# A change to a kernel

A Trainium2 kernel in raw Bass. Each change is traced through the code before it is run; then its result is given, and at the end why.

## The inputs

From the reference program:

~~~python
kernel_name = 'mk_cond_resid_d4_seqx_r2_4bebe5'
~~~

The reference program's inputs, by name, type and shape:

~~~text
x: float32 [32, 128, 2048]
cond_128: float32 [32, 128]
fside_S_0: float32 [128]
L0_cond_W0: float32 [128, 128]
L0_cond_b0: float32 [128]
L0_cond_W1: float32 [128, 128]
L0_cond_b1: float32 [128]
L0_cond_W2: float32 [128, 8]
L0_cond_b2: float32 [8]
L0_cond_weight: float32 [8, 128, 128, 1]
L0_cond_bias_k: float32 [8, 128]
L1_cond_weight: float32 [128, 32, 9]
L1_cond_c_weight: float32 [128, 128]
L2_cond_W0: float32 [128, 128]
L2_cond_b0: float32 [128]
L2_cond_W1: float32 [128, 128]
L2_cond_b1: float32 [128]
L2_cond_W2: float32 [128, 8]
L2_cond_b2: float32 [8]
L2_cond_weight: float32 [8, 128, 128, 1]
L2_cond_bias_k: float32 [8, 128]
L3_cond_W0: float32 [128, 128]
L3_cond_b0: float32 [128]
L3_cond_W1: float32 [128, 128]
L3_cond_b1: float32 [128]
L3_cond_W2: float32 [128, 8]
L3_cond_b2: float32 [8]
L3_cond_weight: float32 [8, 128, 128, 1]
L3_cond_bias_k: float32 [8, 128]
~~~

## The kernel

This version passes the check below. Parts that the changes do not touch are left out, as marked.

~~~python
from contextlib import ExitStack
import concourse.bass as bass
from concourse import mybir
F32 = mybir.dt.float32
F32R = mybir.dt.float32r
ALU = mybir.AluOpType
ACT = mybir.ActivationFunctionType
AX_X = mybir.AxisListType.X
P = 128
B = 32
L = 2048
K = 8
PH = 4
G = 4
CG = P // G
T = L // PH
TAPS = 9
SHIFTS = 3
NL = 3
OG = 16
NOG = P // OG
# ... lines 22 to 37 stand in the diff
        self.known = isinstance(i, int)
        self.u = BODY * i + r if self.known else None
    def has(self, lead):
        return not self.known or 0 <= self.u + lead < UNITS
    def is_first(self, lead, unit=0):
        return self.known and self.u + lead == unit
    def quarter(self, lead):
        return (self.r + lead) % PH
    def side(self, lead):
        return (self.r + lead) % 2
    def pair_side(self, lead):
        return (self.r + lead) // PH % 2
    def count(self, per, lead, extra=0):
        return self.i * (BODY * per) + (per * (self.r + lead) + extra)
    def uses(self, per, lead, extra=0):
        return self.i * (BODY // 2 * per) + (per * ((self.r + lead) // 2) + extra)
    def pairs(self, per, lead, extra=0):
        return self.i * (BODY // PH * per) + (per * ((self.r + lead) // PH) + extra)
# ... lines 56 to 61 stand in the diff
    with eng.Fori(LOOP_FROM // BODY, (LOOP_TO + 1) // BODY) as i:
        for r in range(BODY):
# ... lines 64 to 71 stand in the diff
        def sem(name):
            return ctx.enter_context(nc.semaphore(name))
        def two(name, shape, dt=F32):
            return [sb(f"{name}{j}", shape, dt) for j in range(2)]
        x_sb = two("x_sb", [P, PAIR, T])
        x_hi = two("x_hi", [P, PAIR, T], F32R)
        x_lo = two("x_lo", [P, PAIR, T], F32R)
        x1_chan = two("x1_chan", [P, PAIR, T])
        x1_poly = two("x1_poly", [P, G, PAIR, T])
        x1_hi = two("x1_hi", [P, PAIR, T + 2], F32R)
        x1_lo = two("x1_lo", [P, PAIR, T + 2], F32R)
        x2_poly = two("x2_poly", [P, PAIR, T])
        x2_chan = two("x2_chan", [P, PH, PAIR, T])
        x2_hi = two("x2_hi", [P, PAIR, T], F32R)
        x2_lo = two("x2_lo", [P, PAIR, T], F32R)
        y_sb = two("y_sb", [P, PAIR, T])
# ... lines 88 to 90 left out
        m_lo = two("m_lo", [P, PAIR, P], F32R)
        cur = two("cur", [P, COLS])
        a0_all = sb("a0_all", [P, B, P])
        m_all = sb("m_all", [P, B, P])
        conv_hi = sb("conv_hi", [P, G, SHIFTS, P], F32R)
        conv_lo = sb("conv_lo", [P, G, SHIFTS, P], F32R)
        c0_all = sb("c0_all", [P, B + PAIR])
        c2_all = sb("c2_all", [P, B])
# ... lines 99 to 121 stand in the diff
        lsub = sb("lsub", [B, NL, K])
        lexp = sb("lexp", [B, NL, K])
# ... lines 124 to 143 stand in the diff
            return ctx.enter_context(nc.psum_tensor(name, [P, PAIR, 512], F32))
        l0_ps = banks("l0_ps")
        cv_ps = banks("cv_ps")
# ... lines 147 to 153 stand in the diff
        remap1 = [sem(f"remap1_{j}") for j in range(2)]
# ... lines 155 to 161 stand in the diff
        mix_out = sem("mix_out")
        bias_out = sem("bias_out")
        m_made = sem("m_made")
        m_out = sem("m_out")
        e_out = sem("e_out")
        zero_cols = sem("zero_cols")
        zero_consts = sem("zero_consts")
        conv_split = sem("conv_split")
        cur_set = sem("cur_set")
        a0_split = sem("a0_split")
        m_split = sem("m_split")
        x_hi_done = sem("x_hi_done")
        x_lo_done = sem("x_lo_done")
        l0_done = sem("l0_done")
        x1_out = sem("x1_out")
        x1_hi_done = sem("x1_hi_done")
        x1_lo_done = sem("x1_lo_done")
        conv_done = sem("conv_done")
        x2_out = sem("x2_out")
        x2_hi_done = sem("x2_hi_done")
        x2_lo_done = sem("x2_lo_done")
# ... lines 183 to 188 stand in the diff
            def load(s):
                wait(sp, x_lo_done, s.count(1, X_LOAD, -1))
# ... lines 191 to 220 stand in the diff
                    for p in range(PH):
                        sp.dma_start(x2_chan[s.pair_side(CONV)][CG * g:CG * (g + 1), p],
                                     x2_poly[j][CG * p:CG * (p + 1)]).then_inc(remap2[j], DMA)
            run_steps(sp, step, FIRST + 1)
            for j in range(2):
# ... lines 226 to 296 stand in the diff
                    for n, (w, a) in enumerate(((a0_hi, x_hi), (a0_lo, x_hi), (a0_hi, x_lo))):
                        mm = pe.matmul(l0_ps[:, k, 0:T], w[m][:, k, :], a[j][:, k, :], start=(n == 0), stop=(n == 2))
                    mm.then_inc(l0_done, 1)
            def convolve(s):
                pe.wait_ge(x1_lo_done, s.count(1, CONV, 1))
# ... lines 302 to 307 stand in the diff
                    n = 0
                    for sh in range(SHIFTS):
                        for w, a in ((conv_hi, x1_hi), (conv_lo, x1_hi), (conv_hi, x1_lo)):
                            mm = pe.matmul(cv_ps[:, k, 0:T], w[:, g, sh, :], a[j][:, k, sh:sh + T],
                                           start=(n == 0), stop=(n == 3 * SHIFTS - 1))
                            n += 1
                    mm.then_inc(conv_done, 1)
            def output(s):
                pe.wait_ge(x2_lo_done, s.count(1, OUTPUT, 1))
                if s.quarter(OUTPUT) == 0:
                    pe.wait_ge(m_split, s.pairs(2, OUTPUT, 2))
                j, m = s.side(OUTPUT), s.pair_side(OUTPUT)
                for k in range(PAIR):
                    wait(pe, y_out, s.count(2, OUTPUT, k - 1))
                    for n, (w, a) in enumerate(((m_hi, x2_hi), (m_lo, x2_hi), (m_hi, x2_lo))):
                        mm = pe.matmul(y_ps[:, k, 0:T], w[m][:, k, :], a[j][:, k, :], start=(n == 0), stop=(n == 2))
                    mm.then_inc(y_done, 1)
            def step(s):
                if s.has(LAYER0):
                    layer0(s)
                if s.has(CONV):
# ... lines 329 to 352 stand in the diff
                    act.wait_ge(cur_set, s.pairs(3, 0, 3 * 3))
                if s.has(LAYER0):
                    j = s.side(LAYER0)
                    wait(act, remap1[j], s.uses(ROWS_DMA, LAYER0))
                    if s.quarter(LAYER0) == 0:
                        wait(act, x1_lo_done, s.count(1, LAYER0, -PH))
                    if s.is_first(LAYER0, PH):
                        act.wait_ge(conv_split, 2)
                        act.wait_ge(mix_made, NL * NOG)
                    for k in range(PAIR):
                        act.wait_ge(l0_done, s.count(2, LAYER0, k + 1))
                        col = C_C0 + PAIR * (((s.r % PH) + LAYER0) // PH - 1) + k
                        nc.scalar.activation(x1_chan[j][:, k, :], l0_ps[:, k, 0:T], ACT.Identity,
                                             bias=c[:, col:col + 1]).then_inc(x1_out, 1)
# ... lines 367 to 373 left out
                if s.has(CONV):
                    j = s.side(CONV)
                    wait(act, remap2[j], s.uses(ROWS_DMA, CONV))
                    if s.quarter(CONV) == 0:
                        wait(act, x2_lo_done, s.count(1, CONV, -PH))
                    if s.is_first(CONV):
                        act.wait_ge(m_made, B // PAIR)
                    for k in range(PAIR):
                        act.wait_ge(conv_done, s.count(2, CONV, k + 1))
                        col = C_D + G * k + s.quarter(CONV)
                        nc.scalar.activation(x2_poly[j][:, k, :], cv_ps[:, k, 0:T], ACT.Identity,
                                             bias=c[:, col:col + 1]).then_inc(x2_out, 1)
                if s.has(OUTPUT):
                    j = s.side(OUTPUT)
                    wait(act, stored[j], s.uses(DMA, OUTPUT))
                    for k in range(PAIR):
                        act.wait_ge(y_done, s.count(2, OUTPUT, k + 1))
# ... lines 391 to 409 stand in the diff
                to = cur[s.pair_side(0)]
                base = s.pairs(PAIR, 0)
                for table, col, ahead, width, per in ((c0_all, C_C0, PAIR, 2 * PAIR, 1), (d_all, C_D, 0, PAIR, G),
                                                      (e_all, C_E, -2 * PAIR, 2 * PAIR, 1)):
                    lo, hi = 0, width
                    if s.known:
                        lo, hi = max(0, -(base + ahead)), min(width, B - (base + ahead))
                    if lo >= hi:
                        nc.gpsimd.memset(to[:, col:col + 1], 0.0).then_inc(cur_set, 1)
                        continue
                    src = table[:, bass.ds(base + (ahead + lo), hi - lo)]
                    dst = to[:, col + per * lo:col + per * hi]
                    if per > 1:
# ... lines 423 to 428 stand in the diff
                if s.known and s.u + PH > LAST:
                    return
                if s.is_first(0):
                    pool.wait_ge(e_out, B // PAIR)
                if not s.known:
                    pool.wait_ge(x1_out, s.count(2, LAYER0, 0))
                    pool.wait_ge(x2_out, s.count(2, CONV, 0))
                    pool.wait_ge(y_out, s.count(2, OUTPUT, 0))
                else:
                    for done, lead in ((x1_out, LAYER0), (x2_out, CONV), (y_out, OUTPUT)):
                        wait(pool, done, 2 * min(s.u + lead, UNITS))
                set_cur(ahead)
            set_cur(Step(-1, 0))
            run_steps(pool, step, -BODY)
        @block.vector
        def _(dve):
# ... lines 445 to 492 stand in the diff
                wait(dve, l0_done, s.count(2, X_SPLIT, -2))
                nc.vector.tensor_copy(x_hi[j][:], x_sb[j][:]).then_inc(x_hi_done, 1)
                dve.wait_ge(x_hi_done, s.count(1, X_SPLIT, 1))
                nc.vector.tensor_tensor(x_lo[j][:], x_sb[j][:], x_hi[j][:].bitcast(F32),
                                        ALU.subtract).then_inc(x_lo_done, 1)
            def split_weights(s, lead, every, hi, lo, done, reader):
                m = s.pair_side(lead)
                src = every[:, bass.ds(s.pairs(PAIR, lead), PAIR), :]
                wait(dve, reader, s.count(2, lead, -2 * PH))
                nc.vector.tensor_scalar(hi[m][:], src, 1.0, None, ALU.mult).then_inc(done, 1)
                dve.wait_ge(done, s.pairs(2, lead, 1))
                nc.vector.tensor_tensor(lo[m][:], src, hi[m][:].bitcast(F32), ALU.subtract).then_inc(done, 1)
            def step(s):
                if s.has(X1_SPLIT):
# ... lines 507 to 512 left out
                    dve.wait_ge(x1_hi_done, s.count(1, X1_SPLIT, 1))
                    nc.vector.tensor_tensor(x1_lo[j][:, :, 1:T + 1], x1_poly[m][:, g],
                                            x1_hi[j][:, :, 1:T + 1].bitcast(F32), ALU.subtract).then_inc(x1_lo_done, 1)
# ... lines 516 to 520 left out
                if s.has(X2_SPLIT):
                    j, m, p = s.side(X2_SPLIT), s.pair_side(X2_SPLIT), s.quarter(X2_SPLIT)
                    if p == 0:
                        if s.is_first(X2_SPLIT):
                            dve.wait_ge(m_out, B // PAIR)
                        split_weights(s, X2_SPLIT, m_all, m_hi, m_lo, m_split, y_done)
                        for h in range(2):
                            dve.wait_ge(remap2[h], s.uses(ROWS_DMA, X2_SPLIT, 2 * ROWS_DMA))
                    dve.wait_ge(x2_hi_done, s.count(1, X2_SPLIT, 1))
# ... lines 530 to 597 stand in the diff
    from concourse.bass_utils import run_bass_kernel_spmd
    a = {n: np.asarray(v) for n, v in inputs.items()}
    layers = ("L0", "L2", "L3")
    def stack(name, axis):
        return np.stack([a[f"{n}_cond_{name}"] for n in layers], axis=axis)
    taps = a["L1_cond_weight"].reshape(G, CG, CG, TAPS)
    conv = np.zeros((PH, CG, G, SHIFTS, PH, CG), np.float32)
# ... lines 605 to 608 left out
                if 0 <= k < TAPS:
                    conv[q, :, :, s, p, :] = taps[:, :, :, k].transpose(2, 0, 1)
    def by_phase(m):
        m = m.reshape(m.shape[0], G, 1, CG)
        return np.broadcast_to(m, (m.shape[0], G, PH, CG)).reshape(m.shape[0], G, P)
    def by_columns(m):
        return m.reshape(K, NOG, OG, P).transpose(0, 2, 1, 3).reshape(K * OG, NOG, P)
# ... lines 616 to 631 stand in the diff
    for name in _INS:
        v = np.ascontiguousarray(laid[name])
        arrays[f"in_{name}_dram"] = v
        args.append(nc.dram_tensor(f"in_{name}_dram", v.shape, mybir.dt.from_np(v.dtype), kind="ExternalInput").ap())
    args.append(nc.dram_tensor("out_dram", (B, P, PH, T), F32, kind="ExternalOutput").ap())
    cond_resid_kernel(nc, *args)
    got = run_bass_kernel_spmd(nc, [arrays], core_ids=[0]).results[0]["out_dram"]
    return np.ascontiguousarray(got.transpose(0, 1, 3, 2)).reshape(B, P, L)
~~~

## The check

Each version is built for the chip and then run in the instruction-level simulator with its race detector on. The run must end, and the outputs must be finite and agree with the reference within bounds. A version can fail by a data race, a semaphore race, a deadlock, NaN or inf, wrong values, a read of memory that it has not written, or a refusal by the build. The simulator fills memory that was never written with NaN and refuses most reads of bytes that still belong to an earlier tile.

## Change 1, to the kernel above

~~~diff
--- before.py
+++ after.py
@@ -22,16 +22,16 @@
 DMA = 16
 PAIR = 2
 UNITS = B // PAIR * PH
-X_LOAD, X_SPLIT, LAYER0, X1_SPLIT, CONV, X2_SPLIT, OUTPUT, STORE = 7, 6, 5, 1, 0, -5, -6, -7
+X_LOAD, X_SPLIT, LAYER0, X1_SPLIT, CONV, X2_SPLIT, OUTPUT, STORE = 8, 7, 6, 1, 0, -5, -6, -7
 FIRST, LAST = -X_LOAD, UNITS - 1 - STORE
 BODY = 8
 LOOP_FROM, LOOP_TO = 2 * BODY, UNITS - BODY - 1
 C_C0, C_D, C_E = 0, 4, 12
 COLS = 16
-ERF_P = [-2.72614225801306e-10, 2.77068142495902e-08, -2.10102402082508e-06, -5.69250639462346e-05,
-         -7.34990630326855e-04, -2.95459980854025e-03, -1.60960333262415e-02]
-ERF_Q = [-1.45660718464996e-05, -2.13374055278905e-04, -1.68282697438203e-03, -7.37332916720468e-03,
-         -1.42647390514189e-02]
+N_COND, N_W0, N_B0, N_B1 = 0, B, B + NL * P, B + NL * P + NL
+N_W1 = N_B1 + NL
+N_W2 = N_W1 + NL * P
+NET_COLS = N_W2 + NL * K
 class Step:
     def __init__(self, i, r):
         self.i, self.r = i, r
@@ -56,6 +56,14 @@
 def wait(eng, semaphore, value):
     if not isinstance(value, int) or value > 0:
         eng.wait_ge(semaphore, value)
+def share(s, total, first, end):
+    if not s.known or not first <= s.u < end:
+        return range(0)
+    return range(total * (s.u - first) // (end - first), total * (s.u + 1 - first) // (end - first))
+def mixes_of(s):
+    return [NOG + n for n in share(s, (NL - 1) * NOG, -LAYER0, -LAYER0 // 2)]
+def pairs_of(s):
+    return share(s, B // PAIR, -LAYER0 // 2, 0)
 def run_steps(eng, body, first=FIRST):
     for u in range(first, LOOP_FROM):
         body(Step(u // BODY, u % BODY))
@@ -64,8 +72,7 @@
             body(Step(i, r))
     for u in range(LOOP_TO + 1, LAST + 1):
         body(Step(u // BODY, u % BODY))
-def cond_resid_kernel(nc, x, cond_t, w0, w1, w2, b0, b1, b2, mix, bias0, bias2, bias3, conv, c_weight,
-                      fside, eye, mask, out):
+def cond_resid_kernel(nc, x, net, rows, consts, mix, bias, conv, c_weight, out):
     with ExitStack() as ctx:
         def sb(name, shape, dt=F32):
             return ctx.enter_context(nc.sbuf_tensor(name, shape, dt))
@@ -99,23 +106,12 @@
         c3_all = sb("c3_all", [P, B])
         d_all = sb("d_all", [P, B, G])
         e_all = sb("e_all", [P, B])
-        eye_sb = sb("eye_sb", [P, P])
-        cond_sb = sb("cond_sb", [P, B])
-        w2_sb = sb("w2_sb", [P, NL, K])
-        b0_sb = sb("b0_sb", [P, NL])
-        b1_sb = sb("b1_sb", [P, NL])
-        b2_sb = sb("b2_sb", [1, NL * K])
-        mask_sb = sb("mask_sb", [P, OG])
-        bias0_sb = sb("bias0_sb", [K, P])
-        bias2_sb = sb("bias2_sb", [K, P])
-        bias3_sb = sb("bias3_sb", [K, P])
-        fside_sb = sb("fside_sb", [1, G, P])
+        consts_sb = sb("consts_sb", [P, P + OG])
+        eye_sb, mask_sb = consts_sb[:, 0:P], consts_sb[:, P:P + OG]
+        rows_sb = sb("rows_sb", [1, NL * K + G * P])
+        b2_row, fside_row = rows_sb[:, 0:NL * K], rows_sb[:, NL * K:].rearrange("p (g m) -> p g m", g=G)
+        bias_sb = sb("bias_sb", [K, NL, P])
         ones_sb = sb("ones_sb", [1, B])
-        pre = sb("pre", [P, NL, B])
-        arg = sb("arg", [P, NL, B])
-        sq = sb("sq", [P, NL, B])
-        num = sb("num", [P, NL, B])
-        den = sb("den", [P, NL, B])
         hid0 = sb("hid0", [P, NL, B])
         hid1 = sb("hid1", [P, NL, B])
         lmax = sb("lmax", [B, NL])
@@ -124,20 +120,31 @@
         lsum = sb("lsum", [B, NL])
         linv = sb("linv", [B, NL])
         att = sb("att", [B, NL, K, OG])
+        att_hi = sb("att_hi", [P, NL, B], F32R)
+        att_lo = sb("att_lo", [P, NL, B])
         att_t = sb("att_t", [K, NL, B])
         def part(buf, pattern, at, size):
             return buf[:].rearrange(pattern)[:, at:at + size]
         late = (x1_poly[1], "p g b t -> p (g b t)")
         conv_f = part(*late, 0, G * SHIFTS * P).rearrange("p (g s m) -> p g s m", g=G, s=SHIFTS)
         cw_sb = part(*late, 1536, G * P).rearrange("p (g m) -> p g m", g=G)
-        spread = part(*late, 2048, NL * B * OG).rearrange("p (n b o) -> p n b o", n=NL, b=B)
-        last = (y_sb[0], "p b t -> p (b t)")
-        mix0_sb = part(*last, 0, NOG * P).rearrange("p (g m) -> p g m", g=NOG)
-        last = (y_sb[1], "p b t -> p (b t)")
-        w0_sb = part(*last, 0, NL * P).rearrange("p (n m) -> p n m", n=NL)
-        w1_sb = part(*last, NL * P, NL * P).rearrange("p (n m) -> p n m", n=NL)
-        mix23_sb = [part(buf, "p b t -> p (b t)", 0, NOG * P).rearrange("p (g m) -> p g m", g=NOG)
-                    for buf in x2_poly]
+        def halves(hi, lo, at):
+            return [b[:, at:at + B * OG].rearrange("p (b o) -> p b o", b=B) for b in (hi, lo)]
+        flat = "p b t -> p (b t)"
+        spare = [buf[1][:].rearrange(flat) for buf in (x1_hi, x1_lo)]
+        after_a0 = [buf[0][:].rearrange(flat) for buf in (x1_hi, x1_lo)]
+        spread = [halves(*spare, 0), halves(*spare, B * OG), halves(*after_a0, 0)]
+        def by_og(buf):
+            return part(buf, flat, 0, NOG * P).rearrange("p (g m) -> p g m", g=NOG)
+        mix_f = [by_og(y_sb[0]), by_og(x2_poly[0]), by_og(x2_poly[1])]
+        mix_parts = [(by_og(x1_hi[0]), by_og(x1_lo[0])), (by_og(x2_hi[0]), by_og(x2_lo[0])),
+                     (by_og(x2_hi[1]), by_og(x2_lo[1]))]
+        net_sb = part(y_sb[1], flat, 0, NET_COLS)
+        cond_sb = net_sb[:, N_COND:N_COND + B]
+        w0_sb = net_sb[:, N_W0:N_W0 + NL * P].rearrange("p (n m) -> p n m", n=NL)
+        w1_sb = net_sb[:, N_W1:N_W1 + NL * P].rearrange("p (n m) -> p n m", n=NL)
+        w2_sb = net_sb[:, N_W2:N_W2 + NL * K].rearrange("p (n k) -> p n k", n=NL)
+        b0_sb, b1_sb = net_sb[:, N_B0:N_B0 + NL], net_sb[:, N_B1:N_B1 + NL]
         a23_all = [buf[:].rearrange("p q b t -> p (q b t)").rearrange("p (n m) -> p n m", n=B)
                    for buf in x2_chan]
         def banks(name):
@@ -147,7 +154,9 @@
         y_ps = banks("y_ps")
         mix_ps = banks("mix_ps")
         net_loaded = sem("net_loaded")
-        mix_loaded = sem("mix_loaded")
+        net2_loaded = sem("net2_loaded")
+        consts_loaded = sem("consts_loaded")
+        mix_loaded = [sem(f"mix_loaded{n}") for n in range(NL)]
         bias_loaded = sem("bias_loaded")
         conv_loaded = sem("conv_loaded")
         x_loaded = [sem(f"x_loaded{j}") for j in range(2)]
@@ -155,7 +164,16 @@
         remap2 = [sem(f"remap2_{j}") for j in range(2)]
         stored = [sem(f"stored{j}") for j in range(2)]
         ones_set = sem("ones_set")
-        setup_step = sem("setup_step")
+        chain = sem("chain")
+        pool_chain = sem("pool_chain")
+        gelus = sem("gelus")
+        logits_less_max = sem("logits_less_max")
+        att_ready = sem("att_ready")
+        att_split = sem("att_split")
+        att_t_ready = sem("att_t_ready")
+        spread_hi = [sem(f"spread_hi{n}") for n in range(NL)]
+        spread_lo = [sem(f"spread_lo{n}") for n in range(NL)]
+        mix_split = [sem(f"mix_split{n}") for n in range(NL)]
         setup_pe = sem("setup_pe")
         exp_done = sem("exp_done")
         mix_made = sem("mix_made")
@@ -183,6 +201,8 @@
         y_done = sem("y_done")
         y_out = sem("y_out")
         ROWS_DMA = 4 * DMA
+        prep_ps = [mix_ps[:, 0, :], mix_ps[:, 1, :], cv_ps[:, 0, :], cv_ps[:, 1, :]]
+        RING = len(prep_ps)
         block = ctx.enter_context(nc.Block())
         @block.sync
         def _(sp):
@@ -191,30 +211,30 @@
                 sp.dma_start(x_sb[s.side(X_LOAD)][:],
                              x[bass.ds(s.pairs(PAIR, X_LOAD), PAIR), :, s.quarter(X_LOAD), :].rearrange(
                                  "b c t -> c b t")).then_inc(x_loaded[s.side(X_LOAD)], DMA)
-            for dst, src in ((cond_sb[:], cond_t), (w0_sb, w0), (b0_sb[:], b0), (w1_sb, w1), (b1_sb[:], b1),
-                             (w2_sb[:], w2), (b2_sb[:], b2)):
-                sp.dma_start(dst, src).then_inc(net_loaded, DMA)
-            for dst, src in ((eye_sb[:], eye), (mask_sb[:], mask), (mix0_sb, mix[:, 0]), (mix23_sb[0], mix[:, 1]),
-                             (mix23_sb[1], mix[:, 2])):
-                sp.dma_start(dst, src).then_inc(mix_loaded, DMA)
-            load(Step(-1, 1))
-            for dst, src in ((bias0_sb[:], bias0), (bias2_sb[:], bias2), (bias3_sb[:], bias3), (cw_sb, c_weight),
-                             (fside_sb[:], fside)):
-                sp.dma_start(dst, src).then_inc(bias_loaded, DMA)
+            sp.dma_start(net_sb[:, :N_W1], net[:, :N_W1]).then_inc(net_loaded, DMA)
+            sp.dma_start(net_sb[:, N_W1:], net[:, N_W1:]).then_inc(net2_loaded, DMA)
+            sp.dma_start(rows_sb[:], rows).then_inc(net2_loaded, DMA)
+            sp.dma_start(consts_sb[:], consts).then_inc(consts_loaded, DMA)
+            sp.dma_start(mix_f[0], mix[:, 0]).then_inc(mix_loaded[0], DMA)
+            load(Step(-1, 0))
+            sp.dma_start(bias_sb[:], bias).then_inc(bias_loaded, DMA)
+            sp.dma_start(cw_sb, c_weight).then_inc(bias_loaded, DMA)
+            for n in range(1, NL):
+                sp.dma_start(mix_f[n], mix[:, n]).then_inc(mix_loaded[n], DMA)
             sp.dma_start(conv_f, conv).then_inc(conv_loaded, DMA)
             def step(s):
                 if s.has(X_LOAD):
                     load(s)
-                if s.has(STORE):
-                    wait(sp, y_out, s.count(2, STORE, 2))
-                    sp.dma_start(out[bass.ds(s.pairs(PAIR, STORE), PAIR), :, s.quarter(STORE), :].rearrange(
-                        "b c t -> c b t"), y_sb[s.side(STORE)][:]).then_inc(stored[s.side(STORE)], DMA)
                 if s.has(LAYER0):
                     q, j = s.quarter(LAYER0), s.side(LAYER0)
                     wait(sp, x1_out, s.count(2, LAYER0, 2))
                     for g in range(G):
                         sp.dma_start(x1_poly[s.pair_side(LAYER0)][CG * q:CG * (q + 1), g],
                                      x1_chan[j][CG * g:CG * (g + 1)]).then_inc(remap1[j], DMA)
+                if s.has(STORE):
+                    wait(sp, y_out, s.count(2, STORE, 2))
+                    sp.dma_start(out[bass.ds(s.pairs(PAIR, STORE), PAIR), :, s.quarter(STORE), :].rearrange(
+                        "b c t -> c b t"), y_sb[s.side(STORE)][:]).then_inc(stored[s.side(STORE)], DMA)
                 if s.has(CONV):
                     g, j = s.quarter(CONV), s.side(CONV)
                     wait(sp, x2_out, s.count(2, CONV, 2))
@@ -226,71 +246,81 @@
                 sp.wait_ge(stored[j], DMA * (UNITS // 2))
         @block.tensor
         def _(pe):
-            pe.wait_ge(net_loaded, 7 * DMA)
+            pe.wait_ge(net_loaded, DMA)
             for n in range(NL):
-                mm = pe.matmul(y_ps[:, 0, B * n:B * (n + 1)], w0_sb[:, n, :], cond_sb[:], start=True, stop=True)
-            mm.then_inc(setup_pe, 1)
-            pe.wait_ge(setup_step, HID0)
+                pe.matmul(y_ps[:, 0, B * n:B * (n + 1)], w0_sb[:, n, :], cond_sb, start=True,
+                          stop=True).then_inc(setup_pe, 1)
+            pe.wait_ge(net2_loaded, 2 * DMA)
             for n in range(NL):
-                mm = pe.matmul(y_ps[:, 1, B * n:B * (n + 1)], w1_sb[:, n, :], hid0[:, n, :], start=True, stop=True)
-            mm.then_inc(setup_pe, 1)
+                pe.wait_ge(gelus, n + 1)
+                pe.matmul(y_ps[:, 1, B * n:B * (n + 1)], w1_sb[:, n, :], hid0[:, n, :], start=True,
+                          stop=True).then_inc(setup_pe, 1)
             logits = y_ps[0:B, 0, 128:128 + NL * K]
             pe.wait_ge(ones_set, 1)
-            pe.matmul(logits, ones_sb[:], b2_sb[:], start=True, stop=False, skip_group_check=True)
-            pe.wait_ge(setup_step, HID1)
+            pe.matmul(logits, ones_sb[:], b2_row, start=True, stop=False, skip_group_check=True)
             for n in range(NL):
+                pe.wait_ge(gelus, NL + n + 1)
                 mm = pe.matmul(logits[:, K * n:K * (n + 1)], hid1[:, n, :], w2_sb[:, n, :], start=False, stop=True,
                                skip_group_check=True)
             mm.then_inc(setup_pe, 1)
-            pe.wait_ge(mix_loaded, 5 * DMA)
-            pe.wait_ge(setup_step, ATT)
+            pe.wait_ge(consts_loaded, DMA)
+            pe.wait_ge(att_ready, 1)
             for n in range(NL):
-                pe.matmul(cv_ps[:, 0, B * n:B * (n + 1)], att[:, n].rearrange("b k o -> b (k o)"), eye_sb[0:B, 0:B],
-                          start=True, stop=True)
+                mm = pe.matmul(l0_ps[:, 0, B * n:B * (n + 1)], att[:, n].rearrange("b k o -> b (k o)"),
+                               eye_sb[0:B, 0:B], start=True, stop=True)
+            mm.then_inc(setup_pe, 1)
             for n in range(NL):
-                mm = pe.matmul(cv_ps[0:K, 1, B * n:B * (n + 1)], att[:, n, :, 0], eye_sb[0:B, 0:B], start=True,
+                mm = pe.matmul(l0_ps[0:K, 1, B * n:B * (n + 1)], att[:, n, :, 0], eye_sb[0:B, 0:B], start=True,
                                stop=True)
             mm.then_inc(setup_pe, 1)
-            def mixture(layer):
-                pe.wait_ge(setup_step, SPREAD[layer])
-                w = mix0_sb if layer == 0 else mix23_sb[layer - 1]
-                for o in range(NOG):
-                    n = NOG * layer + o
-                    wait(pe, mix_out, n - 1)
-                    pe.matmul(mix_ps[:, n % 2, :], w[:, o, :], spread[:, layer].rearrange("p b o -> p (b o)"),
-                              start=True, stop=True).then_inc(mix_made, 1)
-            def pair_products(first, end):
-                pe.wait_ge(mix_out, NL * NOG)
-                pe.wait_ge(bias_out, 4)
-                for m in range(first, end):
-                    wait(pe, m_out, m - 1)
-                    wait(pe, e_out, m - 1)
-                    ps = mix_ps[:, m % 2, :]
-                    for k in range(PAIR):
-                        n = PAIR * m + k
-                        pe.matmul(ps[:, P * k:P * (k + 1)], a23_all[0][:, n, :], a23_all[1][:, n, :],
-                                  start=True, stop=True)
-                        mm = pe.matmul(ps[:, PAIR * P + k:PAIR * P + k + 1], a23_all[1][:, n, :], c2_all[:, n:n + 1],
-                                       start=True, stop=True)
-                    mm.then_inc(m_made, 1)
+            def mixture(n):
+                layer, o = n // NOG, n % NOG
+                if o == 0:
+                    pe.wait_ge(mix_split[layer], 2)
+                    pe.wait_ge(spread_hi[layer], 1)
+                    pe.wait_ge(spread_lo[layer], 1)
+                wait(pe, mix_out, n + 1 - RING)
+                (w_hi, w_lo), (a_hi, a_lo) = mix_parts[layer], spread[layer]
+                for k, (w, a) in enumerate(((w_hi, a_hi), (w_lo, a_hi), (w_hi, a_lo))):
+                    mm = pe.matmul(prep_ps[n % RING], w[:, o, :], a.rearrange("p b o -> p (b o)"), start=(k == 0),
+                                   stop=(k == 2))
+                mm.then_inc(mix_made, 1)
+            def pair_product(m):
+                if m == 0:
+                    pe.wait_ge(mix_out, NL * NOG)
+                    pe.wait_ge(bias_out, 4)
+                wait(pe, m_out, m + 1 - RING)
+                wait(pe, e_out, m + 1 - RING)
+                ps = prep_ps[m % RING]
+                for k in range(PAIR):
+                    n = PAIR * m + k
+                    pe.matmul(ps[:, P * k:P * (k + 1)], a23_all[0][:, n, :], a23_all[1][:, n, :],
+                              start=True, stop=True)
+                    mm = pe.matmul(ps[:, PAIR * P + k:PAIR * P + k + 1], a23_all[1][:, n, :], c2_all[:, n:n + 1],
+                                   start=True, stop=True)
+                mm.then_inc(m_made, 1)
             def biases():
-                pe.wait_ge(bias_loaded, 5 * DMA)
+                pe.wait_ge(bias_loaded, 2 * DMA)
                 for g in range(G):
-                    pe.matmul(y_ps[:, 1, 128 + B * g:128 + B * (g + 1)], cw_sb[:, g, :], cond_sb[:], start=True,
+                    pe.matmul(y_ps[:, 1, 128 + B * g:128 + B * (g + 1)], cw_sb[:, g, :], cond_sb, start=True,
                               stop=False)
-                    pe.matmul(y_ps[:, 1, 128 + B * g:128 + B * (g + 1)], fside_sb[:, g, :], ones_sb[:],
+                    pe.matmul(y_ps[:, 1, 128 + B * g:128 + B * (g + 1)], fside_row[:, g, :], ones_sb[:],
                               start=False, stop=True)
-                pe.wait_ge(setup_step, ATT_T)
-                for n, b in enumerate((bias0_sb, bias2_sb, bias3_sb)):
-                    mm = pe.matmul(y_ps[:, 0, 256 + B * n:256 + B * (n + 1)], b[:], att_t[:, n, :], start=True,
-                                   stop=True)
+                pe.wait_ge(att_t_ready, 1)
+                for n in range(NL):
+                    mm = pe.matmul(y_ps[:, 0, 256 + B * n:256 + B * (n + 1)], bias_sb[:, n, :], att_t[:, n, :],
+                                   start=True, stop=True)
                 mm.then_inc(setup_pe, 1)
-            mixture(0)
+            for n in range(NOG):
+                mixture(n)
             biases()
             def layer0(s):
                 pe.wait_ge(x_lo_done, s.count(1, LAYER0, 1))
                 if s.quarter(LAYER0) == 0:
                     pe.wait_ge(a0_split, s.pairs(2, LAYER0, 2))
+                if s.is_first(LAYER0):
+                    pe.wait_ge(att_split, 2)
+                    pe.wait_ge(att_t_ready, 1)
                 j, m = s.side(LAYER0), s.pair_side(LAYER0)
                 for k in range(PAIR):
                     wait(pe, x1_out, s.count(2, LAYER0, k - 1))
@@ -302,6 +332,8 @@
                 if s.is_first(CONV):
                     pe.wait_ge(conv_split, 2)
                     pe.wait_ge(zero_cols, 4)
+                    pe.wait_ge(m_out, B // PAIR)
+                    pe.wait_ge(e_out, B // PAIR)
                 j, g = s.side(CONV), s.quarter(CONV)
                 for k in range(PAIR):
                     wait(pe, x2_out, s.count(2, CONV, k - 1))
@@ -329,24 +361,23 @@
                     convolve(s)
                 if s.has(OUTPUT):
                     output(s)
-                if s.is_first(LAYER0, 0):
-                    mixture(1)
-                if s.is_first(LAYER0, 1):
-                    mixture(2)
-                if s.is_first(LAYER0, 2):
-                    pair_products(0, B // PAIR // 2)
-                if s.is_first(LAYER0, 3):
-                    pair_products(B // PAIR // 2, B // PAIR)
+                for n in mixes_of(s):
+                    mixture(n)
+                for m in pairs_of(s):
+                    pair_product(m)
             run_steps(pe, step)
         @block.scalar
         def _(act):
-            act.wait_ge(setup_step, LSUB)
+            for layer, (bias, to) in enumerate(((b0_sb, hid0), (b1_sb, hid1))):
+                for n in range(NL):
+                    act.wait_ge(setup_pe, NL * layer + n + 1)
+                    nc.scalar.activation(to[:, n, :], y_ps[:, layer, B * n:B * (n + 1)], ACT.Gelu,
+                                         bias=bias[:, n:n + 1]).then_inc(gelus, 1)
+            act.wait_ge(logits_less_max, 1)
             nc.scalar.activation(lexp[:], lsub[:], ACT.Exp).then_inc(exp_done, 1)
-            def m_evacuate(first, end):
-                for m in range(first, end):
-                    act.wait_ge(m_made, m + 1)
-                    nc.scalar.activation(m_all[:, PAIR * m:PAIR * (m + 1), :].rearrange("p n m -> p (n m)"),
-                                         mix_ps[:, m % 2, 0:PAIR * P], ACT.Identity).then_inc(m_out, 1)
+            for n in range(1, NL):
+                act.wait_ge(mix_loaded[n], DMA)
+                nc.scalar.activation(mix_parts[n][0], mix_f[n], ACT.Identity).then_inc(mix_split[n], 1)
             def step(s):
                 c = cur[s.pair_side(0)]
                 if s.r % PH == 0 or s.is_first(LAYER0):
@@ -391,19 +422,34 @@
                         col = C_E + PAIR * (((s.r % PH) + OUTPUT) // PH + 2) + k
                         nc.scalar.activation(y_sb[j][:, k, :], y_ps[:, k, 0:T], ACT.Identity,
                                              bias=c[:, col:col + 1]).then_inc(y_out, 1)
-                if s.is_first(LAYER0, 2):
-                    m_evacuate(0, B // PAIR // 2)
-                if s.is_first(LAYER0, 3):
-                    m_evacuate(B // PAIR // 2, B // PAIR)
+                for m in pairs_of(s):
+                    act.wait_ge(m_made, m + 1)
+                    nc.scalar.activation(m_all[:, PAIR * m:PAIR * (m + 1), :].rearrange("p n m -> p (n m)"),
+                                         prep_ps[m % RING][:, 0:PAIR * P], ACT.Identity).then_inc(m_out, 1)
             run_steps(act, step)
         @block.gpsimd
         def _(pool):
             nc.gpsimd.memset(ones_sb[:], 1.0).then_inc(ones_set, 1)
             for j in range(2):
-                for buf in (x1_hi[j], x1_lo[j]):
-                    nc.gpsimd.memset(buf[:, :, 0:T + 2:T + 1].bitcast(F32), 0.0).then_inc(zero_cols, 1)
                 nc.gpsimd.memset(cur[j][:], 0.0).then_inc(zero_consts, 1)
             nc.gpsimd.memset(c0_all[:, B:], 0.0).then_inc(zero_consts, 1)
+            def spread_part(layer, half):
+                src = (att_hi[:].bitcast(F32), att_lo[:])[half][:, layer, :]
+                nc.gpsimd.tensor_tensor(spread[layer][half], src.unsqueeze(2).to_broadcast([P, B, OG]),
+                                        mask_sb.unsqueeze(1).to_broadcast([P, B, OG]),
+                                        ALU.mult).then_inc((spread_hi, spread_lo)[half][layer], 1)
+            pool.wait_ge(consts_loaded, DMA)
+            pool.wait_ge(att_split, 2)
+            spread_part(0, 1)
+            for n in range(1, NL):
+                if n == NL - 1:
+                    pool.wait_ge(mix_made, NOG)
+                spread_part(n, 0)
+                spread_part(n, 1)
+                pool.wait_ge(mix_loaded[n], DMA)
+                pool.wait_ge(mix_split[n], 1)
+                nc.gpsimd.tensor_tensor(mix_parts[n][1], mix_f[n], mix_parts[n][0].bitcast(F32),
+                                        ALU.subtract).then_inc(mix_split[n], 1)
             pool.wait_ge(zero_consts, 3)
             pool.wait_ge(bias_out, 4)
             def set_cur(s):
@@ -423,6 +469,19 @@
                         dst = dst.rearrange("p (n g) -> p n g", g=per)
                     nc.gpsimd.tensor_copy(dst, src).then_inc(cur_set, 1)
             def step(s):
+                if s.is_first(X_SPLIT):
+                    pool.wait_ge(conv_loaded, DMA)
+                    nc.gpsimd.tensor_tensor(conv_f[:, :, 1, :], conv_f[:, :, 1, :],
+                                            eye_sb.unsqueeze(1).to_broadcast([P, G, P]), ALU.add).then_inc(pool_chain, 1)
+                    pool.wait_ge(pool_chain, 1)
+                    nc.gpsimd.tensor_copy(conv_hi[:], conv_f).then_inc(conv_split, 1)
+                    pool.wait_ge(conv_split, 1)
+                    nc.gpsimd.tensor_tensor(conv_lo[:], conv_f, conv_hi[:].bitcast(F32),
+                                            ALU.subtract).then_inc(conv_split, 1)
+                    pool.wait_ge(mix_made, NL * NOG)
+                    for j in range(2):
+                        for buf in (x1_hi[j], x1_lo[j]):
+                            nc.gpsimd.memset(buf[:, :, 0:T + 2:T + 1].bitcast(F32), 0.0).then_inc(zero_cols, 1)
                 if s.r % PH:
                     return
                 ahead = Step(s.i, s.r + PH) if not s.known else Step((s.u + PH) // BODY, (s.u + PH) % BODY)
@@ -445,48 +504,16 @@
             steps = [0]
             def after(ins):
                 steps[0] += 1
-                ins.then_inc(setup_step, 1)
-                dve.wait_ge(setup_step, steps[0])
-            def gelu(ps, bias, to):
-                for n in range(NL):
-                    steps[0] += 1
-                    nc.vector.tensor_scalar(pre[:, n, :], ps[:, B * n:B * (n + 1)], bias[:, n:n + 1], None,
-                                            ALU.add).then_inc(setup_step, 1)
-                dve.wait_ge(setup_step, steps[0])
-                after(nc.vector.tensor_scalar(arg[:], pre[:], 0.7071067811865476, 4.0, ALU.mult, ALU.min))
-                after(nc.vector.tensor_scalar(arg[:], arg[:], -4.0, None, ALU.max))
-                after(nc.vector.tensor_tensor(sq[:], arg[:], arg[:], ALU.mult))
-                after(nc.vector.tensor_scalar(num[:], sq[:], ERF_P[0], ERF_P[1], ALU.mult, ALU.add))
-                after(nc.vector.tensor_scalar(den[:], sq[:], ERF_Q[0], ERF_Q[1], ALU.mult, ALU.add))
-                after(nc.vector.tensor_tensor(num[:], num[:], sq[:], ALU.mult))
-                for c in ERF_P[2:-1]:
-                    after(nc.vector.scalar_tensor_tensor(out=num[:], in0=num[:], scalar=c, in1=sq[:], op0=ALU.add,
-                                                         op1=ALU.mult))
-                after(nc.vector.scalar_tensor_tensor(out=num[:], in0=num[:], scalar=ERF_P[-1], in1=arg[:],
-                                                     op0=ALU.add, op1=ALU.mult))
-                after(nc.vector.tensor_tensor(den[:], den[:], sq[:], ALU.mult))
-                for c in ERF_Q[2:-1]:
-                    after(nc.vector.scalar_tensor_tensor(out=den[:], in0=den[:], scalar=c, in1=sq[:], op0=ALU.add,
-                                                         op1=ALU.mult))
-                after(nc.vector.tensor_scalar(den[:], den[:], ERF_Q[-1], None, ALU.add))
-                after(nc.vector.reciprocal(den[:], den[:]))
-                after(nc.vector.tensor_tensor(num[:], num[:], den[:], ALU.mult))
-                after(nc.vector.tensor_scalar(num[:], num[:], 1.0, 0.5, ALU.add, ALU.mult))
-                after(nc.vector.tensor_tensor(to[:], num[:], pre[:], ALU.mult))
-            def spread_att(layer):
-                after(nc.vector.tensor_tensor(spread[:, layer],
-                                              cv_ps[:, 0, B * layer:B * (layer + 1)].unsqueeze(2).to_broadcast([P, B, OG]),
-                                              mask_sb[:].unsqueeze(1).to_broadcast([P, B, OG]), ALU.mult))
-                assert steps[0] == SPREAD[layer]
-            def mix_evacuate(layer):
+                ins.then_inc(chain, 1)
+                dve.wait_ge(chain, steps[0])
+            def mix_evacuate(n):
+                layer, o = n // NOG, n % NOG
                 to = a0_all if layer == 0 else a23_all[layer - 1]
-                for o in range(NOG):
-                    n = NOG * layer + o
-                    dve.wait_ge(mix_made, n + 1)
-                    nc.vector.tensor_tensor(to[:, :, OG * o:OG * (o + 1)],
-                                            mix_ps[:, n % 2, :].rearrange("p (b o) -> p b o", b=B),
-                                            eye_sb[:, OG * o:OG * (o + 1)].unsqueeze(1).to_broadcast([P, B, OG]),
-                                            ALU.add).then_inc(mix_out, 1)
+                dve.wait_ge(mix_made, n + 1)
+                nc.vector.tensor_tensor(to[:, :, OG * o:OG * (o + 1)],
+                                        prep_ps[n % RING].rearrange("p (b o) -> p b o", b=B),
+                                        eye_sb[:, OG * o:OG * (o + 1)].unsqueeze(1).to_broadcast([P, B, OG]),
+                                        ALU.add).then_inc(mix_out, 1)
             def split_x(s):
                 j = s.side(X_SPLIT)
                 dve.wait_ge(x_loaded[j], s.uses(DMA, X_SPLIT, DMA))
@@ -530,68 +557,51 @@
                     wait(dve, y_done, s.count(2, X2_SPLIT, -2))
                     nc.vector.tensor_tensor(x2_lo[j][:], x2_chan[m][:, p], x2_hi[j][:].bitcast(F32),
                                             ALU.subtract).then_inc(x2_lo_done, 1)
-                if s.is_first(LAYER0, 0):
-                    spread_att(1)
-                    mix_evacuate(1)
-                if s.is_first(LAYER0, 1):
-                    spread_att(2)
-                    mix_evacuate(2)
-                    dve.wait_ge(conv_loaded, DMA)
-                    for g in range(G):
-                        after(nc.vector.tensor_tensor(conv_f[:, g, 1, :], conv_f[:, g, 1, :], eye_sb[:], ALU.add))
-                    nc.vector.tensor_copy(conv_hi[:], conv_f).then_inc(conv_split, 1)
-                    dve.wait_ge(conv_split, 1)
-                    nc.vector.tensor_tensor(conv_lo[:], conv_f, conv_hi[:].bitcast(F32),
-                                            ALU.subtract).then_inc(conv_split, 1)
-                if s.is_first(LAYER0, 2) or s.is_first(LAYER0, 3):
-                    half = B // PAIR // 2
-                    first = half * s.quarter(LAYER0) - 2 * half
-                    for m in range(first, first + half):
-                        dve.wait_ge(m_out, m + 1)
-                        nc.vector.tensor_tensor(e_all[:, PAIR * m:PAIR * (m + 1)],
-                                                mix_ps[:, m % 2, PAIR * P:PAIR * (P + 1)],
-                                                c3_all[:, PAIR * m:PAIR * (m + 1)], ALU.add).then_inc(e_out, 1)
-            dve.wait_ge(net_loaded, 7 * DMA)
-            dve.wait_ge(setup_pe, 1)
-            gelu(y_ps[:, 0], b0_sb, hid0)
-            assert steps[0] == HID0
-            split_x(Step(-1, 2))
-            dve.wait_ge(setup_pe, 2)
-            gelu(y_ps[:, 1], b1_sb, hid1)
-            assert steps[0] == HID1
-            dve.wait_ge(setup_pe, 3)
+                for n in mixes_of(s):
+                    mix_evacuate(n)
+                for m in pairs_of(s):
+                    dve.wait_ge(m_out, m + 1)
+                    nc.vector.tensor_tensor(e_all[:, PAIR * m:PAIR * (m + 1)],
+                                            prep_ps[m % RING][:, PAIR * P:PAIR * (P + 1)],
+                                            c3_all[:, PAIR * m:PAIR * (m + 1)], ALU.add).then_inc(e_out, 1)
+            dve.wait_ge(mix_loaded[0], DMA)
+            nc.vector.tensor_copy(mix_parts[0][0], mix_f[0]).then_inc(mix_split[0], 1)
+            dve.wait_ge(mix_split[0], 1)
+            nc.vector.tensor_tensor(mix_parts[0][1], mix_f[0], mix_parts[0][0].bitcast(F32),
+                                    ALU.subtract).then_inc(mix_split[0], 1)
+            dve.wait_ge(setup_pe, 2 * NL + 1)
             logits = y_ps[0:B, 0, 128:128 + NL * K].rearrange("b (n k) -> b n k", n=NL)
             after(nc.vector.tensor_reduce(lmax[:], logits, AX_X, ALU.max))
-            after(nc.vector.tensor_tensor(lsub[:], logits, lmax[:].unsqueeze(2).to_broadcast([B, NL, K]), ALU.subtract))
-            assert steps[0] == LSUB
+            nc.vector.tensor_tensor(lsub[:], logits, lmax[:].unsqueeze(2).to_broadcast([B, NL, K]),
+                                    ALU.subtract).then_inc(logits_less_max, 1)
             dve.wait_ge(exp_done, 1)
             after(nc.vector.tensor_reduce(lsum[:], lexp[:], AX_X, ALU.add))
             after(nc.vector.reciprocal(linv[:], lsum[:]))
-            after(nc.vector.tensor_tensor(att[:], lexp[:].unsqueeze(3).to_broadcast([B, NL, K, OG]),
-                                          linv[:].unsqueeze(2).unsqueeze(3).to_broadcast([B, NL, K, OG]), ALU.mult))
-            assert steps[0] == ATT
-            dve.wait_ge(mix_loaded, 5 * DMA)
-            dve.wait_ge(setup_pe, 4)
-            spread_att(0)
-            after(nc.vector.tensor_copy(att_t[:], cv_ps[0:K, 1, 0:NL * B].rearrange("k (n b) -> k n b", n=NL)))
-            assert steps[0] == ATT_T
-            mix_evacuate(0)
-            dve.wait_ge(setup_pe, 5)
+            nc.vector.tensor_tensor(att[:], lexp[:].unsqueeze(3).to_broadcast([B, NL, K, OG]),
+                                    linv[:].unsqueeze(2).unsqueeze(3).to_broadcast([B, NL, K, OG]),
+                                    ALU.mult).then_inc(att_ready, 1)
+            dve.wait_ge(consts_loaded, DMA)
+            dve.wait_ge(setup_pe, 2 * NL + 2)
+            att_ps = l0_ps[:, 0, 0:NL * B].rearrange("p (n b) -> p n b", n=NL)
+            nc.vector.tensor_copy(att_hi[:], att_ps).then_inc(att_split, 1)
+            dve.wait_ge(att_split, 1)
+            nc.vector.tensor_tensor(att_lo[:], att_ps, att_hi[:].bitcast(F32), ALU.subtract).then_inc(att_split, 1)
+            nc.vector.tensor_tensor(spread[0][0], att_hi[:, 0, :].bitcast(F32).unsqueeze(2).to_broadcast([P, B, OG]),
+                                    mask_sb.unsqueeze(1).to_broadcast([P, B, OG]), ALU.mult).then_inc(spread_hi[0], 1)
+            dve.wait_ge(setup_pe, 2 * NL + 3)
+            nc.vector.tensor_copy(att_t[:], l0_ps[0:K, 1, 0:NL * B].rearrange("k (n b) -> k n b",
+                                                                              n=NL)).then_inc(att_t_ready, 1)
+            for n in range(NOG):
+                mix_evacuate(n)
+            split_x(Step(-1, BODY - X_SPLIT))
+            dve.wait_ge(setup_pe, 2 * NL + 4)
             for n, to in enumerate((c0_all, c2_all, c3_all)):
                 nc.vector.tensor_copy(to[:, 0:B], y_ps[:, 0, 256 + B * n:256 + B * (n + 1)]).then_inc(bias_out, 1)
             nc.vector.tensor_copy(d_all[:].rearrange("p n g -> p g n"),
                                   y_ps[:, 1, 128:128 + G * B].rearrange("p (g n) -> p g n", g=G)).then_inc(bias_out, 1)
             dve.wait_ge(mix_out, NOG)
             run_steps(dve, step, -X_SPLIT)
-GELU_STEPS = 3 + 3 + 2 + 1 + (len(ERF_P) - 3) + 1 + 1 + (len(ERF_Q) - 3) + 1 + 4
-HID0 = GELU_STEPS
-HID1 = HID0 + GELU_STEPS
-LSUB = HID1 + 2
-ATT = LSUB + 3
-ATT_T = ATT + 2
-SPREAD = [ATT + 1, ATT + 3, ATT + 4]
-_INS = ["x", "cond_t", "w0", "w1", "w2", "b0", "b1", "b2", "mix", "bias0", "bias2", "bias3", "conv", "c_weight",
-        "fside", "eye", "mask"]
+_INS = ["x", "net", "rows", "consts", "mix", "bias", "conv", "c_weight"]
 def kernel(**inputs):
     import numpy as np
     import concourse.bacc as bacc
@@ -616,16 +626,16 @@
     w = [a[f"{n}_cond_weight"][..., 0] for n in layers]
     laid = {
         "x": a["x"].reshape(B, P, T, PH).transpose(0, 1, 3, 2),
-        "cond_t": a["cond_128"].T,
-        "w0": stack("W0", 1), "w1": stack("W1", 1), "w2": stack("W2", 1),
-        "b0": stack("b0", 1), "b1": stack("b1", 1), "b2": stack("b2", 0).reshape(1, NL * K),
+        "net": np.concatenate([a["cond_128"].T, stack("W0", 1).reshape(P, NL * P), stack("b0", 1), stack("b1", 1),
+                               stack("W1", 1).reshape(P, NL * P), stack("W2", 1).reshape(P, NL * K)], axis=1),
+        "rows": np.concatenate([stack("b2", 0).reshape(1, NL * K), by_phase(a["fside_S_0"].reshape(1, P)).reshape(1, -1)],
+                               axis=1),
+        "consts": np.concatenate([np.eye(P, dtype=np.float32), np.tile(np.eye(OG, dtype=np.float32), (K, 1))],
+                                 axis=1),
         "mix": np.stack([by_columns(w[0]), by_columns(w[1].transpose(0, 2, 1)), by_columns(w[2])], axis=1),
-        "bias0": a["L0_cond_bias_k"], "bias2": a["L2_cond_bias_k"], "bias3": a["L3_cond_bias_k"],
+        "bias": stack("bias_k", 1),
         "conv": conv.reshape(P, G, SHIFTS, P),
         "c_weight": by_phase(a["L1_cond_c_weight"].T),
-        "fside": by_phase(a["fside_S_0"].reshape(1, P)),
-        "eye": np.eye(P, dtype=np.float32),
-        "mask": np.tile(np.eye(OG, dtype=np.float32), (K, 1)),
     }
     nc = bacc.Bacc("TRN2", target_bir_lowering=False, num_devices=1)
     arrays, args = {}, []
~~~

### Trace

1. The hunks in order.
- Constants: `X_LOAD, X_SPLIT, LAYER0` become 8, 7, 6, so FIRST = -8; `NET_COLS` = 32+384+3+3+384+24 = 830.
- `share`, `mixes_of`, `pairs_of` spread the preparation over steps.
- Inputs are merged into `net`, `rows`, `consts`, `bias`.
- New `att_hi`, `att_lo`. `spread` aliases `x1_hi/x1_lo`, `mix_parts` aliases `x1_hi[0]/x1_lo[0]` and `x2_hi/x2_lo`, `mix_f` aliases `y_sb[0]` and `x2_poly`, `net_sb` aliases `y_sb[1]`.
- New semaphores; `prep_ps` is a ring of 4 banks from `mix_ps` and `cv_ps`.
- SP: loads regrouped; STORE moved after LAYER0.
- PE: `att` transposes move to `l0_ps`; `mixture` uses three F32R matmuls; new waits in `layer0` and `convolve`.
- ACT: `ACT.Gelu`, hi copies of mixes 1 and 2, `m_all` evacuation.
- Pool: spreads, lo halves, conv split, zero columns moved later.
- DVE: erf chain removed, `att` split, evacuations per step.
- Host layout follows.

2. Schedules. `mixes_of`: total 16, first -6, end -3. u=-6 gives n=8..12, u=-5 gives 13..17, u=-4 gives 18..23. `pairs_of`: total 16 over u=-3..-1 gives m=0..4, 5..9, 10..15. DVE starts at u=-7 and PE at -8, so both cover all of these.

3. `setup_pe` counts. W0 gives 1..3, W1 4..6, logits 7, `att` transpose 8, `att_t` 9, biases 10. DVE waits for 7, 8, 9, 10 (`2 * NL + 1` to `+ 4`), which agrees.

4. Does ACT read a bank while PE still writes it? PE issues `pe.matmul(y_ps[:, 0, B * n:B * (n + 1)], w0_sb[:, n, :], ...).then_inc(setup_pe, 1)` for n = 0, 1, 2, with only `net_loaded` waited before the loop. `y_ps` is `[P, PAIR, 512]` F32, so `y_ps[:, 0]` is one 2 KiB bank, and columns 0..31, 32..63, 64..95 all lie in it on 128 partitions. ACT runs `act.wait_ge(setup_pe, NL * layer + n + 1)`, which is 1 for layer 0, n=0, and then reads `y_ps[:, 0, 0:32]`. At `setup_pe` = 1 only matmul 0 is complete; matmuls 1 and 2 wait on nothing from ACT. The old code incremented once, after the third matmul, and DVE waited for that. The Trainium skill, "PSUM — Partial Sum Buffer", states that two engines on one bank and quadrant collide even on disjoint columns, and that guards must go by bank, not address. Nothing orders Gelu 0 against matmuls 1 and 2. This is a bank conflict, at the first compute of the kernel.

5. Layer 1 has the same form. W1 matmul n waits `gelus` ≥ n+1 and writes `y_ps[:, 1, 32n:...]`. ACT's first layer-1 Gelu waits `setup_pe` ≥ 4 and reads bank 1 columns 0..31. Matmuls n=1 and n=2 need only `gelus` 2 and 3, both from layer 0, so they are unordered against that read.

6. The logits bias matmul. `pe.matmul(logits, ones_sb[:], b2_row, start=True...)` writes bank 0, partitions 0..31. It follows W1 matmul n=2, which waited `gelus` ≥ 3, so all bank-0 Gelu reads are complete. `b2_row` is covered by `net2_loaded` ≥ 32, the full count of both DMAs. Closed.

7. `l0_ps` reuse. The first `layer0` waits `att_split` 2 and `att_t_ready` 1, after the DVE reads of both banks. The DVE read of bank 0 at `setup_pe` 8 overlaps only PE writes to bank 1. No conflict.

8. `biases()` writes `y_ps[:, 1]` and `y_ps[:, 0, 256:]` after `mixture(0)`, which waited `spread_hi[0]`. That follows `att_ready`, hence the logits reads and, through `gelus` 6, the Gelu reads. Ordered.

9. The ring. `mixture(n)` waits `mix_out` ≥ n-3 before reusing `prep_ps[n % 4]`: n=4 needs 1, n=23 needs 20. `pair_product(0)` waits `mix_out` 24; m=15 waits `m_out` and `e_out` ≥ 12. DVE reads a bank after `m_out` ≥ m+1, so after ACT's read. The first `convolve` waits `m_out` and `e_out` 16 before writing `cv_ps`. Closed by those waits.

10. Aliases in `x1_hi[0]/x1_lo[0]`. `mix_parts[0]` occupies flat 0..1023. `spread[2]` overwrites 0..511 after `pool.wait_ge(mix_made, NOG)`, when mixtures 0..7 are done. Zero columns are written after `mix_made` 24. The DVE X1 split first runs at u=-1, after `mix_evacuate(23)` at u=-4 waited `mix_made` 24. It writes columns 1..T and the memset writes 0 and T+1, which are disjoint.

11. `spread[0][0]` on DVE reads `att_hi` after `att_split` ≥ 1 and `mask_sb` after `consts_loaded`. Pool's spreads follow `att_split` 2. `mix_split[n]` for mixes 1 and 2: ACT gives 1, Pool waits 1 and gives 2, PE waits 2. Each value has one possible source.

12. Late overwrites. ACT writes `x2_poly` at u=0 after `conv_done`, downstream of Pool's lo subtraction through `mix_split` 2 and PE. The remap into `x1_poly[1]` (holding `conv_f`, `cw_sb`) starts at unit 4 of LAYER0, behind `act.wait_ge(conv_split, 2)`. `y_sb` is first written at u=6, far behind `setup_pe` 10.

13. Deadlock? Pool reaches `is_first(X_SPLIT)` at u=-7 after `set_cur(Step(-1, 0))` and, at u=-8, `pool.wait_ge(x1_out...)` of value 2·min(-2, ...) which is skipped, so `cur_set` reaches 6. The conv split precedes `mix_made` 24 on Pool. Mixtures 8..23 need ACT's `x1_out` for units 0..2 through `layer0`; ACT at u=-6 waits `cur_set` `pairs(3, 0, 9)` = -6+0+9 = 3, and at u=-4, -6+3+9 = 6. Both are met before Pool blocks. No cycle appears.

14. `split_x(Step(-1, 1))` is u=-7, unit 0, and `run_steps(dve, step, -X_SPLIT)` also begins at u=-7. The guard against splitting unit 0 twice lies in lines 516 to 520, which are left out; no finding rests on them.

15. Legality and space. Pool touches SBUF only. Each DVE instruction has at most one PSUM input. PSUM stays at 8 banks. SBUF loses the five erf buffers and gains two smaller ones. Whether ACT and Pool may write F32R outputs, the Trainium skill does not say. `ACT.Gelu` is a listed function with a 4 ULP fit.

16. Weighing. The fault that follows from the printed lines is step 4: ACT reads bank 0 of `y_ps` at `setup_pe` = 1 while the next two matmuls into the same bank are unordered with it, repeated on bank 1 in step 5. The missing order holds on every schedule and is met before everything else at run time. It would go unreported only if the detector compared addresses alone, since the columns are disjoint; every other place traced closes. The forecast is a PSUM bank conflict reported as a data race.

Verdict before the run: it fails with a data race (chance of passing: 27 in 100).

### Result

The version failed with a data race.

~~~text
PsumBankConflict: PSUM bank conflict (core 0): Activation READ(y_ps) and the earlier PE WRITE(y_ps) both use PSUM bank 4, partitions 0-31, and nothing orders them: the earlier instruction is PE instruction #3 and engine Activation is only synchronized with PE instructions through #1.
Prior Instruction I-658 :  PE Matmult out=[dt.float32@y_ps_set+64:[[1024, 128], [1, 32]]] in=[dt.float32@y_sb1_set:[[1024, 128], [1, 32]], dt.float32@y_sb1_set+288:[[1024, 128], [1, 128]]] start_tensor_calc=True stop_tensor_calc=True tile_size=(128, 128) tile_position=(0, 0)  update:S[setup_pe]++1
Current Instruction I-2288 : ACT Activation wait:S[setup_pe]>=1 out=[dt.float32@hid0_set:[[96, 128], [1, 32]]] in=[dt.float32@y_ps_set:[[1024, 128], [1, 32]], dt.float32@y_sb1_set+416:[[1024, 128], [1, 1]], 1, 0] func=ActivationFunctionType.Gelu  update:S[gelus]++1
~~~

## Trying a fix

Step 4 found it: `PE instruction #3` is the third W0 matmul into `y_ps` bank 4, while the first Gelu waits `setup_pe>=1` and is synchronized only through #1. Step 5 is the same slip on the other bank. Each layer's Gelus must wait for all NL matmuls.

~~~diff
--- before.py
+++ after.py
@@ -371,5 +371,5 @@
             for layer, (bias, to) in enumerate(((b0_sb, hid0), (b1_sb, hid1))):
                 for n in range(NL):
-                    act.wait_ge(setup_pe, NL * layer + n + 1)
+                    act.wait_ge(setup_pe, NL * (layer + 1))
                     nc.scalar.activation(to[:, n, :], y_ps[:, layer, B * n:B * (n + 1)], ACT.Gelu,
                                          bias=bias[:, n:n + 1]).then_inc(gelus, 1)
~~~

The waits become 3 for layer 0 and 6 for layer 1, so no Gelu reads a bank before its last write. The W0 matmuls need no Gelu, and the W1 matmuls need only `gelus` up to 3, so no cycle forms. Later PE increments follow the counted ones on the same engine. The counts 7 to 10 stand. The main risk is a later fault, among the aliased buffers or in left-out lines, that this early conflict hid. Chance of passing: 83 in 100.

The patched version passed the check.

The pass confirms waits of 3 and 6 and shows no later fault in the simulator; the patched version was not run on a chip. It cures the fault. It gives up the overlap of a layer's first Gelus with its remaining matmuls, so the increments per matmul release no Gelu early. W1 matmul n still starts at `gelus` n+1. The fix's words "before its last write" hold only for the W0 and W1 matmuls: the logits and bias matmuls write these banks later, and the `gelus` waits on PE put them after the Gelus that read the same bank. No pass tested the bank-1 wait alone.

## Why change 1 failed

The deciding rule comes from the Trainium skill, "PSUM — Partial Sum Buffer": two engines must be kept apart per bank and 32-partition quadrant, not per address. Before the change, one `mm.then_inc(setup_pe, 1)` after each loop, and the DVE's wait for it, gave that order.

A chip would be harmed where the two accesses overlap: the same page reports a collision error and wrong reads for a TensorE write against a ScalarE read on disjoint columns.

The trace in hindsight. Step 4 decided it. Step 5's second fault on bank 1 was not reached by the first run; the patched version no longer has it, since its wait is 6. Step 13's `cur_set` values hold: u=-6 has r=2, giving -6+0+9 = 3, u=-4 gives 6, and Pool reaches 6 at u=-8. It overstates one need, "`x1_out` for units 0..2": `layer0` of unit 2 waits for `x1_out` of at most 4, which units 0 and 1 supply, and its conclusion stands. Step 15 is false in "gains two smaller ones": `att_hi` and `att_lo` are `[P, NL, B]`, the same shape as each erf buffer, though nothing turned on it. The result settles step 16's doubt: for two engines in PSUM the detector compares bank and quadrant, not addresses. The build accepted the F32R outputs of step 15. Step 14 rested on left-out lines and drew nothing from them.

To carry over. When a change moves a semaphore increment from the last matmul of a loop onto every matmul, check whether the outputs share a PSUM bank and quadrant. A reader on another engine must be ordered against every write into that bank and quadrant, not only the write of its own columns: it waits for the write, or the write waits for it.
